# A change to a kernel

A Trainium2 kernel in Tile. Each change is traced through the code before it is run; then its result is given, and at the end why.

## The inputs

From the reference program:

~~~python
kernel_name = 'mk_adj_resnorm_d2_adj_256_610800'
def setup_inputs(seed: int = 0):
    np.random.seed(seed)
    _w = jnp.asarray
    def _rec_inputs():
        import jax
        import jax.numpy as jnp
        _gk = jax.random.key(seed)
        x = -0.0005207 + 1.001 * jax.random.normal(jax.random.fold_in(_gk, 1), (8, 2048, 256), jnp.float32)
        _a = jax.random.bernoulli(jax.random.fold_in(_gk, 2), 0.0078125, (2048, 2048))
        _a = jnp.logical_or(_a, jnp.swapaxes(_a, -1, -2))
        _a = jnp.logical_or(_a, jnp.eye(2048, dtype=bool))
        adj = _a.astype(jnp.int32)
        return x, adj
    x, adj = _rec_inputs()
    def _L0_gnn_setup():
        import jax, jax.numpy as jnp
        import numpy as np
        import math
        CHUNK = 256
        NUM_HEADS = 4
        EPS = 1e-05
        key = jax.random.key(seed)
        ks = jax.random.split(key, 12)
        B, N, F = (4, 2048, 256)
        x = jax.random.normal(ks[0], (B, N, F), dtype=jnp.float32)
        adj_matrix = jax.random.randint(ks[1], (N, N), 0, 2, dtype=jnp.int32)
        s = 1.0 / math.sqrt(F)
        Wq = jax.random.normal(ks[2], (F, F), dtype=jnp.float32) * s
        bq = jnp.zeros((F,), dtype=jnp.float32)
        Wk = jax.random.normal(ks[3], (F, F), dtype=jnp.float32) * s
        bk = jnp.zeros((F,), dtype=jnp.float32)
        Wv = jax.random.normal(ks[4], (F, F), dtype=jnp.float32) * s
        bv = jnp.zeros((F,), dtype=jnp.float32)
        Wo = jax.random.normal(ks[5], (F, F), dtype=jnp.float32) * s
        bo = jnp.zeros((F,), dtype=jnp.float32)
        gamma = jnp.ones((F,), dtype=jnp.float32)
        beta = jnp.zeros((F,), dtype=jnp.float32)
        return {'x': x, 'adj_matrix': adj_matrix, 'Wq': Wq, 'bq': bq, 'Wk': Wk, 'bk': bk, 'Wv': Wv, 'bv': bv, 'Wo': Wo, 'bo': bo, 'gamma': gamma, 'beta': beta}
    _L0_gnn_all = _L0_gnn_setup()
    _L0_gnn_in = {k: v for k, v in _L0_gnn_all.items() if k in ('Wq', 'bq', 'Wk', 'bk', 'Wv', 'bv', 'Wo', 'bo', 'gamma', 'beta', )}
    del _L0_gnn_all
    def _L1_gnn_setup():
        import jax, jax.numpy as jnp
        import numpy as np
        B, N, IN_F = (8, 1024, 256)
        N_H, D_F = (4, 64)
        NEG_SLOPE = 0.2
        key = jax.random.key(seed)
        k1, k2, k3, k4 = jax.random.split(key, 4)
        h = jax.random.normal(k1, (B, N, IN_F), dtype=jnp.float32)
        adj = jax.random.randint(k2, (N, N), 0, 2, dtype=jnp.int32)
        W = jax.random.normal(k3, (IN_F, N_H * D_F), dtype=jnp.float32) * IN_F ** (-0.5)
        a = jax.random.normal(k4, (N_H, 2 * D_F), dtype=jnp.float32) * D_F ** (-0.5)
        return {'h': h, 'adj': adj, 'W': W, 'a': a}
    _L1_gnn_all = _L1_gnn_setup()
    _L1_gnn_in = {k: v for k, v in _L1_gnn_all.items() if k in ('W', 'a', )}
    del _L1_gnn_all
    return {
        "x": x,
        "adj": adj,
        "L0_gnn_Wq": _L0_gnn_in["Wq"],
        "L0_gnn_bq": _L0_gnn_in["bq"],
        "L0_gnn_Wk": _L0_gnn_in["Wk"],
        "L0_gnn_bk": _L0_gnn_in["bk"],
        "L0_gnn_Wv": _L0_gnn_in["Wv"],
        "L0_gnn_bv": _L0_gnn_in["bv"],
        "L0_gnn_Wo": _L0_gnn_in["Wo"],
        "L0_gnn_bo": _L0_gnn_in["bo"],
        "L0_gnn_gamma": _L0_gnn_in["gamma"],
        "L0_gnn_beta": _L0_gnn_in["beta"],
        "L1_gnn_W": _L1_gnn_in["W"],
        "L1_gnn_a": _L1_gnn_in["a"],
    }
~~~

## The kernel

This version passes the check below. Parts that the changes do not touch are left out, as marked.

~~~python
from contextlib import ExitStack
import concourse.bass as bass
import concourse.tile as tile
from concourse import mybir
from concourse.masks import make_identity
from concourse._compat import with_exitstack
F32 = mybir.dt.float32
BF16 = mybir.dt.bfloat16
I32 = mybir.dt.int32
I8 = mybir.dt.int8
U8 = mybir.dt.uint8
AF = mybir.ActivationFunctionType
ALU = mybir.AluOpType
AX = mybir.AxisListType
P = 128
CH = 512
# ... lines 17 to 36 left out
):
    nc = tc.nc
    B, N, F = x.shape
    H, D = a_src.shape
    NT = N // P
    NCH = N // CH
    KC = F // P
    HP = H // 2
    D1 = D + 1
    EPS = 1e-5
    SLOPE = 0.2
    CHUNK = 256
    NK = N // CHUNK
    KT = CHUNK // P
    QT = CH // P
# ... lines 52 to 54 left out
    assert D == 64 and KC == HP and 2 * D == P and sum(BANKS) == NT
    SQ = 32
    QS = HP * NK
    SLOTS = NCH * QS
    UNITS = [(m, h) for m in range(len(BANKS)) for h in range(H)]
# ... lines 60 to 81 stand in the diff
                mybir.EngineType.PE,
                mybir.EngineType.Activation,
                mybir.EngineType.DVE,
                mybir.EngineType.Pool,
                mybir.EngineType.SP,
            }
# ... lines 88 to 96 stand in the diff
    vaug = big.tile([P, NT, H, D1], F32, tag="vaug", name="vaug")
    clipD = [tc.dram_tile([P, NT, CH], I8, name=f"clipD{q}") for q in range(NCH)]
    edgeD = [tc.dram_tile([P, NT, n * P], U8, name=f"edgeD{m}") for m, n in enumerate(BANKS)]
    rowD = tc.dram_tile([B, H, N], F32, name="rowD")
    x1D = tc.dram_tile([B, N, F], F32, name="x1D")
    ctxD = tc.dram_tile([B, N, F], F32, name="ctxD")
# ... lines 103 to 106 left out
    def weights(ap, name):
        t = consts.tile([P, KC, F], F32, tag=name, name=name)
        nc.scalar.dma_start(out=t, in_=ap.rearrange("(c p) f -> p c f", p=P))
        return t
    def column(ap, name):
        t = consts.tile([P, KC], F32, tag=name, name=name)
        nc.scalar.dma_start(out=t, in_=ap.rearrange("(c p) -> p c", p=P))
        return t
    def row(ap, name):
        t = consts.tile([P, F], F32, tag=name, name=name)
# ... lines 117 to 121 left out
    wq_sb = weights(wqT, "wq_sb")
    bq_sb = column(bq, "bq_sb")
# ... lines 124 to 128 left out
    w1_sb = consts.tile([P, KC, F + 2 * H], F32, tag="w1_sb", name="w1_sb")
    nc.scalar.dma_start(out=w1_sb[:, :, :F], in_=w1.rearrange("(c p) f -> p c f", p=P))
    nhalf = consts.tile([P, QT], F32, tag="nhalf", name="nhalf")
    nc.gpsimd.memset(nhalf, -0.5)
    nc.gpsimd.memset(vaug[:, :, :, D:D1], 1.0)
    aa = []
    for a in (a_src, a_dst):
        a_sb = small.tile([P, F], F32, tag="acc", name="a_sb")
        nc.scalar.dma_start(out=a_sb, in_=a.rearrange("h d -> (h d)").partition_broadcast(P))
        aa.append(a_sb)
    def finish_constants():
        for k, a_sb in enumerate(aa):
            for c in range(KC):
                wa = small.tile([P, F], F32, tag="ee", name="wa")
                nc.vector.tensor_mul(wa, w1_sb[:, c, :F], a_sb)
                nc.vector.tensor_reduce(
                    w1_sb[:, c, F + k * H : F + (k + 1) * H],
                    wa.rearrange("p (h d) -> p h d", h=H),
# ... lines 147 to 153 stand in the diff
                lhsT=bv_sb[:, c : c + 1].to_broadcast([P, P]),
                rhs=wo_sb[:, c, :],
                start=(c == 0),
                stop=(c == KC - 1),
            )
        nc.vector.scalar_tensor_tensor(
# ... lines 160 to 165 stand in the diff
            outgoing.pop(0)()
    class Masks:
        def __init__(self):
            self.pieces = [
                (QT * q + u, m) for q in range(NCH) for m in range(len(BANKS)) for u in range(QT)
            ]
            self.raw, self.bits, self.done = [], [], []
            self.next = 0
        def step(self):
            send()
            if self.next < len(self.pieces):
                t, m = self.pieces[self.next]
                n, j0 = BANKS[m], FIRST[m]
                araw = ep.tile([P, WIDE * P], I32, tag="e", name="araw")
                nc.sync.dma_start(
                    out=araw[:, : n * P], in_=adj[t * P : (t + 1) * P, j0 * P : (j0 + n) * P]
                )
                self.raw.append((t, m, araw))
                self.next += 1
            if self.bits:
                t, m, ab = self.bits.pop(0)
                self.turn(t, m, ab)
            if len(self.raw) > 2 or (self.raw and self.next == len(self.pieces)):
                t, m, araw = self.raw.pop(0)
                w = BANKS[m] * P
                ab = small.tile([P, WIDE * P], BF16, tag="hh", name="ab")
                nc.vector.tensor_scalar(ab[:, :w], araw[:, :w], 0, None, ALU.not_equal)
                self.bits.append((t, m, ab))
        def left(self):
# ... lines 195 to 201 stand in the diff
            nc.vector.tensor_scalar(clip[:, :n], pm[:, :n], 2 * CLIP, -CLIP, ALU.mult, ALU.add)
            edge = small.tile([P, WIDE, P], U8, tag="hp", name="edge")
            nc.scalar.copy(edge[:, :n], pm[:, :n])
            q, u = t // QT, t % QT
            mi = max(k for k in range(len(BANKS)) if FIRST[k] <= t)
            at = (t - FIRST[mi]) * P
            def stores():
                nc.sync.dma_start(
                    out=clipD[q][:, j0 : j0 + n, u * P : (u + 1) * P], in_=clip[:, :n]
                )
                nc.sync.dma_start(out=edgeD[mi][:, j0 : j0 + n, at : at + P], in_=edge[:, :n])
            outgoing.append(stores)
    def by_node(dram, b, g):
        return dram[b, g * CH : (g + 1) * CH, :].rearrange("(t p) f -> p t f", p=P)
    def load_x(b, g, name):
        t = blocks.tile([P, QT, F], F32, tag="xb", name=name)
        nc.sync.dma_start(out=t, in_=by_node(x, b, g))
        return t
    def load_squares(dst, src):
        for c in range(src.shape[1] // P):
# ... lines 222 to 228 left out
        t = blocks.tile([P, KC, CH], F32, tag="xb", name=name)
        load_squares(t, dram[b, g * CH : (g + 1) * CH, :])
        return t
    def turned(t, name):
        dst = blocks.tile([P, KC, CH], F32, tag="xT", name=name)
        nc.vector.transpose(dst.rearrange("p c n -> p (c n)"), t.rearrange("p c n -> p (c n)"))
        return dst
    def transposed(src, name, copy=nc.scalar.copy):
        dst = blocks.tile([P, KC, CH], F32, tag="xT", name=name)
        pt = two_banks([P, KC, CH], "pt")
        for c in range(KC):
            for k in range(QT):
                nc.tensor.transpose(
                    pt[:, c, k * P : (k + 1) * P], src[:, k, c * P : (c + 1) * P], identf
                )
        copy(dst, pt)
        return dst
    def project(b, g):
        cols = slice(g * CH, (g + 1) * CH)
        st = {}
        def load():
            st["x"] = load_turned(x, b, g, "xp") if b else load_x(b, g, "xp")
        def turn():
            if b:
# ... lines 253 to 268 stand in the diff
                        stop=(kc == KC - 1),
# ... lines 270 to 276 stand in the diff
            for u in range(QT):
                for kc in range(KC):
                    nc.tensor.matmul(
                        pv[:, u, :],
                        lhsT=st["xT"][:, kc, u * P : (u + 1) * P],
                        rhs=wv_sb[:, kc, :],
                        start=(kc == 0),
                        stop=(kc == KC - 1),
                    )
            nc.scalar.copy(
                vaug[:, QT * g : QT * (g + 1), :, :D],
                pv.rearrange("p t (h d) -> p t h d", h=H),
            )
        return [
            load,
# ... lines 292 to 298 stand in the diff
    def load_slab(s):
        q, hp, c = where[s]
# ... lines 301 to 309 stand in the diff
            t = KT * c + u
            ps = two_banks([P, 2, CH], "ps")
            for k in range(2):
                rows = slice(k * D, (k + 1) * D)
                nc.tensor.matmul(
                    ps[:, k, :],
                    lhsT=kT[rows, hp, t * P : (t + 1) * P],
                    rhs=qT[rows, hp, cols],
                    start=True,
# ... lines 319 to 324 stand in the diff
            nc.vector.scalar_tensor_tensor(
                pr,
                pss[u],
                -CLIP,
                slab[:, u, :].unsqueeze(1).to_broadcast([P, 2, CH]),
# ... lines 330 to 332 left out
            probs[s].append(pr)
    def exps(s, u):
        pr = probs[s][u]
        nc.scalar.activation(pr, pr, AF.Exp, scale=0.125)
    def product(s, k, alone):
        q, hp, c = where[s]
        if k == 0:
            raws[s] = small.tile([P, 2, QT, D1], F32, tag="raw", name="raw")
        pool, tag = (psL, "psL") if alone and k else (psC, "psC")
        pc = pool.tile([P, QT, D1], F32, tag=tag, name="pc")
        for i in range(QT):
            for u in range(KT):
                for z in range(2):
                    nc.tensor.matmul(
                        pc[z * D : (z + 1) * D, i, :],
                        lhsT=probs[s][u][:, k, i * P + z * D : i * P + (z + 1) * D],
                        rhs=vaug[:, KT * c + u, 2 * hp + k, :],
                        start=(u == 0),
                        stop=(u == KT - 1),
                    )
        nc.scalar.copy(raws[s][:, k], pc)
    def normalize(s):
        q, hp, c = where[s]
        raw = raws.pop(s)
        del probs[s]
        rd = small.tile([P, 2, QT, 1], F32, tag="rd", name="rd")
        nc.vector.reciprocal(rd, raw[:, :, :, D:D1])
        if c == 0:
            accs[q, hp] = small.tile([P, QT, 2, D], F32, tag="acc", name="acc")
        accv = accs[q, hp].rearrange("p t k d -> p k t d")
        part = accv
        if c:
            part = small.tile([P, 2, QT, D], F32, tag="part", name="part", bufs=1)
        nc.gpsimd.tensor_mul(part, raw[:, :, :, :D], rd.to_broadcast([P, 2, QT, D]))
        if c:
            nc.gpsimd.tensor_add(accv, accv, part)
    sums = {}
    def send_context(b, q, hp):
        acc = accs.pop((q, hp))
        cols = slice(hp * P, (hp + 1) * P)
        nc.scalar.dma_start(
            out=by_node(ctxD, b, q)[:, :, cols], in_=acc.rearrange("p t k d -> p t (k d)")
        )
    def load_context(b, q, hp):
        t = small.tile([P, 1, CH], F32, tag="ctx", name="ctx", bufs=1)
        load_squares(t, ctxD[b, q * CH : (q + 1) * CH, hp * P : (hp + 1) * P])
        sums[q, hp] = t
    def turn_context(q, hp):
# ... lines 381 to 387 stand in the diff
            )
        nc.scalar.copy(qT[:, hp, q * CH : (q + 1) * CH], pt)
    class Norm:
        def __init__(self, src, name):
            self.src, self.name = src, name
            self.mv = small.tile([P, QT, 2], F32, tag="mv", name="mv_" + name)
        def stats(self, ks):
            sts = []
            for k in ks:
                st = small.tile([P, 6], F32, tag="st", name="st_" + self.name, bufs=4)
                nc.vector.bn_stats(st, self.src[:, k, :])
                sts.append(st)
            for k, st in zip(ks, sts):
                nc.vector.bn_aggr(self.mv[:, k, :], st)
            if ks[-1] == QT - 1:
                self.rs = small.tile([P, QT], F32, tag="rs", name="rs_" + self.name)
                self.off = small.tile([P, QT], F32, tag="off", name="off_" + self.name)
                nc.vector.tensor_scalar(self.rs, self.mv[:, :, 1], EPS, None, ALU.add)
                nc.vector.tensor_scalar(self.off, self.mv[:, :, 0], -1.0, None, ALU.mult)
                nc.gpsimd.tensor_tensor(self.rs, self.rs, nhalf, ALU.pow)
                nc.gpsimd.tensor_mul(self.off, self.off, self.rs)
        def apply(self, dst):
            for k in range(QT):
                nc.scalar.activation(
                    dst[:, k, :],
                    self.src[:, k, :],
                    AF.Identity,
                    bias=self.off[:, k : k + 1],
                    scale=self.rs[:, k : k + 1],
                )
    class Between:
# ... lines 419 to 425 stand in the diff
        def shift(self):
            row = beta_sb.unsqueeze(1).to_broadcast([P, QT, F])
            nc.vector.tensor_add(self.r, self.r, row)
        def output(self, us):
            n = len(us)
# ... lines 431 to 437 stand in the diff
                    nc.tensor.matmul(
                        po[:, k, :],
                        lhsT=qT[:, c, t * P : (t + 1) * P],
                        rhs=wo_sb[:, c, :],
                        start=(c == 0),
                        stop=(c == KC - 1),
                    )
            self.po = po
        def add(self, us):
            here = slice(us[0], us[0] + len(us))
            nc.vector.tensor_add(self.y[:, here, :], self.po, self.r[:, here, :])
            if us[0] == 0:
                self.a = Norm(self.y, "a")
        def scale(self):
            row = gamma_sb.unsqueeze(1).to_broadcast([P, QT, F])
# ... lines 453 to 456 left out
        def finish(self):
            self.b2.apply(self.y)
            nc.scalar.dma_start(out=by_node(x1D, self.b, self.g), in_=self.y)
        def load(self):
            self.t = load_turned(x1D, self.b, self.g, "x1t")
        def turn(self):
            self.x1T = turned(self.t, "x1T")
        def turn_all(self):
            self.x1T = transposed(self.y, "x1T")
# ... lines 466 to 472 stand in the diff
                for c in range(KC):
                    nc.tensor.matmul(
                        pw[:, k, : F + 2 * H],
                        lhsT=self.x1T[:, c, u * P : (u + 1) * P],
                        rhs=w1_sb[:, c, :],
                        start=(c == 0),
                        stop=(c == KC - 1),
                    )
            nc.scalar.copy(
                self.waug[:, t : t + n, :, :D],
                pw[:, :, :F].rearrange("p k (h d) -> p k h d", h=H),
            )
# ... lines 485 to 513 stand in the diff
        topb = top.unsqueeze(2).to_broadcast([P, H, NT])
        ed = small.tile([P, H, NT], F32, tag="ed", name="ed", bufs=1)
        gd = small.tile([P, H, NT], F32, tag="gd", name="gd")
# ... lines 517 to 528 stand in the diff
                rhs=identf[:H, :H],
                start=True,
                stop=True,
            )
            nc.vector.tensor_copy(top, pb[:, :H])
            nc.vector.tensor_add(s, s, topb)
            nc.vector.tensor_scalar(s, s, FAR, None, ALU.min)
            nc.scalar.activation(s, s, AF.Exp, scale=1.0 - SLOPE)
            nc.vector.tensor_sub(d, d, topb)
            nc.vector.tensor_scalar(d, d, -FAR, None, ALU.max)
# ... lines 539 to 545 stand in the diff
            nc.scalar.dma_start(out=rowD[b].rearrange("h (t p) -> (h t) p", p=P), in_=flat)
            nc.gpsimd.tensor_copy(waug[:, :, :, D], ed.rearrange("p h t -> p t h"))
            for h in range(H):
                nc.gpsimd.tensor_mul(
                    waug[:, :, h, :D],
                    waug[:, :, h, :D],
                    ed[:, h, :].unsqueeze(2).to_broadcast([P, NT, D]),
                )
        return gd, [most, spread, rows]
    class Layer1:
        def __init__(self, b, gd, waug):
# ... lines 557 to 559 left out
            self.tail = []
# ... lines 561 to 563 left out
        def load_row(self, n):
            if n < len(UNITS):
                m, h = UNITS[n]
                srow = small.tile([P, WIDE * P], F32, tag="srow", name="srow")
# ... lines 568 to 572 left out
        def load_edge(self, k):
            n, jg = k // (NT // JG), k % (NT // JG)
            if n < len(UNITS):
                m, _ = UNITS[n]
# ... lines 577 to 582 left out
        def make(self):
# ... lines 584 to 604 left out
        def use(self):
            k = self.used
            n, j = k // NT, k % NT
            m, h = UNITS[n]
            if j == 0:
                self.pa = psL.tile([P, CH], F32, tag="psL", name="pa")
            e = self.e.pop(k)
            for i in range(BANKS[m]):
                for z in range(2):
                    nc.tensor.matmul(
                        self.pa[z * D : (z + 1) * D, i * D1 : (i + 1) * D1],
                        lhsT=e[:, i * P + z * D : i * P + (z + 1) * D],
                        rhs=self.waug[:, j, h, :],
                        start=(j == 0 and i == 0),
                        stop=(j == NT - 1 and i == BANKS[m] - 1),
                        skip_group_check=True,
                    )
# ... lines 622 to 627 stand in the diff
                    self.tail.pop(0)
# ... lines 629 to 647 stand in the diff
                ee,
                1.0,
                hp,
# ... lines 651 to 656 stand in the diff
                self.make()
                self.use()
    class Close:
        def __init__(self, b, g):
            self.b, self.g = b, g
            self.h = h1[:, QT * g : QT * (g + 1), :]
            self.x = blocks.tile([P, QT, F], F32, tag="xb", name="x1g")
            nc.sync.dma_start(out=self.x, in_=by_node(x1D, b, g))
        def add(self):
# ... lines 666 to 674 stand in the diff
        def do(self, s, beside=True, behind=True):
            for g, step in self.table.get(s, ()):
                if step == "load" and behind:
                    self.of[g] = Close(self.b, g)
                elif step == "finish" and behind:
                    self.of[g].finish()
                elif step == "add" and beside:
                    self.of[g].add()
                elif step == "stats" and beside:
                    self.of[g].n.stats((0, 1, 2, 3))
    masks = Masks()
    groups = [project(0, g) for g in range(NCH)]
    groups[0][0]()
    groups[1][0]()
    for _ in range(2):
        masks.step()
    groups[0][1]()
    for g in range(NCH):
        _, _, keys, values, queries = groups[g]
        keys()
        masks.step()
        values()
        masks.step()
        if g + 1 < NCH:
            groups[g + 1][1]()
        if g + 2 < NCH:
            groups[g + 2][0]()
        queries()
        masks.step()
        if g == 1:
            finish_constants()
    CLOSING = {
        -1: [(0, "load")],
        0: [(0, "add"), (1, "load")],
        1: [(0, "stats")],
        2: [(0, "finish")],
        3: [(1, "add"), (2, "load")],
        4: [(1, "stats")],
        5: [(1, "finish")],
        7: [(2, "add"), (3, "load")],
        8: [(2, "stats")],
        10: [(2, "finish")],
        11: [(3, "add")],
        12: [(3, "stats")],
        13: [(3, "finish")],
    }
    CLOSING_ALONE = {
        -1: [(0, "load"), (1, "load")],
        1: [(0, "add")],
        2: [(0, "stats"), (1, "add")],
        3: [(1, "stats")],
        4: [(0, "finish"), (2, "load")],
        5: [(1, "finish"), (3, "load")],
        7: [(2, "add")],
        8: [(2, "stats"), (3, "add")],
        9: [(3, "stats")],
        10: [(2, "finish")],
        11: [(3, "finish")],
    }
    ENDING = {
        25: [(0, "load")],
        28: [(0, "add")],
        29: [(0, "stats")],
        31: [(0, "finish")],
        46: [(1, "load")],
        49: [(1, "add")],
        50: [(1, "stats")],
        52: [(1, "finish")],
        SLOTS - 1: [(2, "load"), (3, "load")],
        SLOTS: [(2, "add"), (2, "stats"), (3, "add"), (3, "stats"), (2, "finish"), (3, "finish")],
    }
    lower = None
    for b in range(B):
# ... lines 748 to 825 stand in the diff
        def ctx():
            context(NCH - 1, 1)
        steps = [
            lambda: group.bias(),
            lambda: group.output(every),
            lambda: group.add(every),
            lambda: (group.shift(), group.a.stats(every)),
            lambda: group.a.apply(group.y),
            lambda: (group.scale(), group.again(), group.b2.stats(every)),
            lambda: group.finish(),
            lambda: group.turn_all(),
            lambda: group.values((0, 1)),
            lambda: group.values((2, 3)),
        ]
# ... lines 840 to 858 stand in the diff
            piece()
        send()
        lower = Layer1(b, gd, waug)
    closing, ending = Closing(B - 2, CLOSING_ALONE), Closing(B - 1, ENDING)
    closing.do(-1)
    for _ in range(STEP):
        lower.make()
    for s in range(SLOTS + 1):
        send()
        if s < SLOTS:
            lower.step()
        else:
            lower.rest(4)
        closing.do(s)
        ending.do(s)
    send()
def kernel(**inputs):
# ... lines 876 to 880 left out
    D = pick("L1_gnn_a").shape[1] // 2
# ... lines 882 to 911 left out
~~~

## The check

Each version is built for the chip and then run in the instruction-level simulator with its race detector on. The run must end, and the outputs must be finite and agree with the reference within bounds. A version can fail by a data race, a semaphore race, a deadlock, NaN or inf, wrong values, a read of memory that it has not written, or a refusal by the build. The simulator fills memory that was never written with NaN and refuses most reads of bytes that still belong to an earlier tile. Tile gives a tile its slot at its first write; tiles of one tag take their slots in the order in which the code first writes them, while other ready work may be reordered; a deadlock over slots is found when the kernel is built. The race detector takes semaphore waits and drains, with what follows from them, as order. Queue order serves between TensorE's matmuls and transposes, except in the row-tile case below; on another engine it does not order a compute instruction's write after an earlier compute instruction's read, whatever the distance. It also counts as data races, when nothing orders them, two engines on one PSUM bank and 32-partition quadrant, reads included; two matmuls from different row tiles of one tiling mode into one bank and quadrant; and two Pool instructions in which different Q7 cores both read or both write the same 16 partitions, the cores being counted from each operand's start partition. A wait on an engine's compute instruction covers its earlier compute instructions. Most reads of SBUF or PSUM bytes last written under another tensor's name are refused, padding included.

## Change 1, to the kernel above

~~~diff
--- before.py
+++ after.py
@@ -60,22 +60,23 @@
     FIRST = [sum(BANKS[:m]) for m in range(len(BANKS))]
     TILES = len(UNITS) * NT
     STEP = TILES // SLOTS
-    LATE = 14
+    LATE = 16
     WIDE = max(BANKS)
-    JG = 4
-    assert TILES == STEP * SLOTS and NT % JG == 0
+    JG = 2
+    PART = 2
+    assert TILES == STEP * SLOTS == 3 * PART * SLOTS // 2 and NT % JG == 0
+    assert LATE * STEP % NT == 0 and LATE % 2 == 0
     consts = ctx.enter_context(tc.tile_pool(name="consts", bufs=1))
     big = ctx.enter_context(tc.tile_pool(name="big", bufs=1))
-    prp = ctx.enter_context(tc.tile_pool(name="prp", bufs=4))
+    prp = ctx.enter_context(tc.tile_pool(name="prp", bufs=6))
     ep = ctx.enter_context(tc.tile_pool(name="ep", bufs=4))
     slabs = ctx.enter_context(tc.tile_pool(name="slabs", bufs=4))
-    edges = ctx.enter_context(tc.tile_pool(name="edges", bufs=3))
+    edges = ctx.enter_context(tc.tile_pool(name="edges", bufs=4))
     blocks = ctx.enter_context(tc.tile_pool(name="blocks", bufs=2))
     small = ctx.enter_context(tc.tile_pool(name="small", bufs=2))
     psA = ctx.enter_context(tc.tile_pool(name="psA", bufs=1, space=bass.MemoryType.PSUM))
     psC = ctx.enter_context(tc.tile_pool(name="psC", bufs=1, space=bass.MemoryType.PSUM))
-    psL = ctx.enter_context(tc.tile_pool(name="psL", bufs=2, space=bass.MemoryType.PSUM))
-    psM = ctx.enter_context(tc.tile_pool(name="psM", bufs=1, space=bass.MemoryType.PSUM))
+    psL = ctx.enter_context(tc.tile_pool(name="psL", bufs=1, space=bass.MemoryType.PSUM))
     ctx.enter_context(
         tc.manual_schedule(
             engines={
@@ -88,9 +89,9 @@
         )
     )
     turn_of = [0]
-    def two_banks(shape, name):
-        turn_of[0] ^= 1
-        return psA.tile(shape, F32, tag=f"psA{turn_of[0]}", name=name)
+    def two_banks(shape, name, dtype=F32):
+        turn_of[0] = (turn_of[0] + 1) % 3
+        return psA.tile(shape, dtype, tag=f"psA{turn_of[0]}", name=name)
     qT = big.tile([P, KC, N], F32, tag="qT", name="qT")
     kT = big.tile([P, KC, N], F32, tag="kT", name="kT")
     h1 = big.tile([P, NT, F], F32, tag="h1", name="h1")
@@ -147,7 +148,7 @@
                     AX.X,
                     ALU.add,
                 )
-        pb0 = psM.tile([P, CH], F32, tag="psM", name="pb0")
+        pb0 = two_banks([P, CH], "pb0")
         for c in range(KC):
             nc.tensor.matmul(
                 pb0[:, :F],
@@ -160,6 +161,7 @@
             bo_sb, pb0[:, :F], float(NK), bo_sb, op0=ALU.mult, op1=ALU.add
         )
         nc.vector.tensor_sub(beta_sb, beta_sb, bo_sb)
+    every = tuple(range(QT))
     outgoing = []
     def send():
         while outgoing:
@@ -195,7 +197,7 @@
             return self.next < len(self.pieces) or self.raw or self.bits
         def turn(self, t, m, ab):
             n, j0 = BANKS[m], FIRST[m]
-            pm = psL.tile([P, WIDE, P], BF16, tag="psL", name="pm")
+            pm = two_banks([P, WIDE, P], "pm", BF16)
             for k in range(n):
                 nc.tensor.transpose(pm[:, k, :], ab[:, k * P : (k + 1) * P], identb)
             clip = small.tile([P, WIDE, P], I8, tag="ee", name="clip")
@@ -253,16 +255,12 @@
                 st["xT"] = turned(st["x"], "xT")
             else:
                 st["xT"] = transposed(st["x"], "xT", nc.vector.tensor_copy)
-        def linear(dst, w, bias, apart=False):
-            if apart:
-                pps = [psL.tile([P, CH], F32, tag="psL", name="pp") for _ in range(KC)]
-            else:
-                pp = two_banks([P, KC, CH], "pp")
-                pps = [pp[:, c, :] for c in range(KC)]
+        def linear(dst, w, bias):
+            pp = two_banks([P, KC, CH], "pp")
             for c in range(KC):
                 for kc in range(KC):
                     nc.tensor.matmul(
-                        pps[c],
+                        pp[:, c, :],
                         lhsT=w[:, kc, c * P : (c + 1) * P],
                         rhs=st["xT"][:, kc, :],
                         start=(kc == 0),
@@ -270,7 +268,7 @@
                     )
             for c in range(KC):
                 nc.scalar.activation(
-                    dst[:, c, cols], pps[c], AF.Identity, bias=bias[:, c : c + 1]
+                    dst[:, c, cols], pp[:, c, :], AF.Identity, bias=bias[:, c : c + 1]
                 )
         def values():
             pv = two_banks([P, QT, F], "pv")
@@ -292,7 +290,7 @@
             turn,
             lambda: linear(kT, wk_sb, bk_sb),
             values,
-            lambda: linear(qT, wq_sb, bq_sb, b > 0 and g == NCH - 1),
+            lambda: linear(qT, wq_sb, bq_sb),
         ]
     where = [(s // QS, s % QS // NK, s % NK) for s in range(SLOTS)]
     slab_of, probs, raws, accs = {}, {}, {}, {}
@@ -301,9 +299,9 @@
         slab = slabs.tile([P, KT, CH], I8, tag="slab", name="slab")
         nc.sync.dma_start(out=slab, in_=clipD[q][:, KT * c : KT * (c + 1), :])
         slab_of[s] = slab
+    scored = {}
     def scores(s):
         q, hp, c = where[s]
-        slab = slab_of.pop(s)
         cols = slice(q * CH, (q + 1) * CH)
         pss = []
         for u in range(KT):
@@ -319,6 +317,9 @@
                     stop=True,
                 )
             pss.append(ps)
+        scored[s] = pss
+    def clip(s):
+        pss, slab = scored.pop(s), slab_of.pop(s)
         probs[s] = []
         for u in range(KT):
             pr = prp.tile([P, 2, CH], F32, tag="pr", name="pr")
@@ -381,7 +382,7 @@
         nc.vector.transpose(qT[:, hp, q * CH : (q + 1) * CH], sums.pop((q, hp))[:, 0, :])
     def context(q, hp):
         acc = accs.pop((q, hp))
-        pt = psM.tile([P, CH], F32, tag="psM", name="pt")
+        pt = two_banks([P, CH], "pt")
         for i in range(QT):
             nc.tensor.transpose(
                 pt[:, i * P : (i + 1) * P], acc[:, i].rearrange("p k d -> p (k d)"), identf
@@ -419,7 +420,7 @@
         def __init__(self, b, g, sd, waug):
             self.b, self.g, self.sd, self.waug = b, g, sd, waug
             self.r = load_x(b, g, "xg")
-            self.y = blocks.tile([P, QT, F], F32, tag="y", name="y")
+            self.y = blocks.tile([P, QT, F], F32, tag="y", name="y", bufs=1)
         def bias(self):
             row = bo_sb.unsqueeze(1).to_broadcast([P, QT, F])
             nc.vector.tensor_add(self.r, self.r, row)
@@ -431,7 +432,7 @@
             if n == QT:
                 po = two_banks([P, QT, F], "po")
             else:
-                po = psM.tile([P, 2, F], F32, tag="psM", name="po")
+                po = two_banks([P, 2, F], "po")
             for k, u in enumerate(us):
                 t = QT * self.g + u
                 for c in range(KC):
@@ -466,7 +467,7 @@
         def values(self, us):
             n, t = len(us), QT * self.g + us[0]
             if n == 1:
-                pw = psM.tile([P, 1, CH], F32, tag="psM", name="pw")
+                pw = two_banks([P, 1, CH], "pw")
             else:
                 pw = two_banks([P, 2, CH], "pw")
             for k, u in enumerate(us):
@@ -485,29 +486,24 @@
             nc.scalar.copy(
                 self.sd[:, :, t : t + n], pw[:, :, F : F + 2 * H].rearrange("p k x -> p x k")
             )
-    AHEAD = {12: lambda o: o.load()}
+    FIRST_OF = {4: lambda o: o.add(every)}
     BESIDE = {
         1: [lambda o: o.bias()],
-        4: [lambda o: o.add((0, 1))],
-        5: [lambda o: o.add((2, 3)), lambda o: o.a.stats((0, 1))],
+        5: [lambda o: o.a.stats((0, 1))],
         6: [lambda o: o.a.stats((2, 3)), lambda o: o.shift()],
         8: [lambda o: o.scale()],
         9: [lambda o: o.again(), lambda o: o.b2.stats((0, 1))],
         10: [lambda o: o.b2.stats((2, 3))],
-        14: [lambda o: o.turn()],
+        15: [lambda o: o.turn()],
     }
     BEHIND = {
-        3: lambda o: o.output((0, 1)),
-        4: lambda o: o.output((2, 3)),
+        3: lambda o: o.output(every),
         7: lambda o: o.a.apply(o.y),
         11: lambda o: o.finish(),
-        14: lambda o: o.values((0,)),
-        15: lambda o: o.values((1,)),
+        13: lambda o: o.load(),
+        15: lambda o: o.values((0, 1)),
     }
-    BESIDE_0 = {i: steps for i, steps in BESIDE.items() if i != 14} | {15: BESIDE[14]}
-    BEHIND_0 = {i: step for i, step in BEHIND.items() if i != 14} | {15: BEHIND[14]}
-    AFTER_0 = {i: lambda o, i=i: o.values((i + 1,)) for i in range(3)}
-    AFTER = {0: lambda o: o.values((2,)), 1: lambda o: o.values((3,))}
+    AFTER = {1: lambda o: o.values((2, 3))}
     def factors(b, sd, waug):
         s, d = sd[:, :H, :], sd[:, H:, :]
         top = small.tile([P, H], F32, tag="top", name="top")
@@ -517,12 +513,12 @@
         st = {}
         def most():
             nc.vector.tensor_reduce(top, d, AX.X, ALU.max)
-            pt = psM.tile([P, CH], F32, tag="psM", name="pt")
+            pt = two_banks([P, CH], "pt")
             nc.tensor.transpose(pt[:H, :P], top, identf)
             st["most"] = small.tile([H, 1], F32, tag="most", name="most")
             nc.vector.tensor_reduce(st["most"], pt[:H, :P], AX.X, ALU.max)
         def spread():
-            pb = psM.tile([P, CH], F32, tag="psM", name="pb")
+            pb = two_banks([P, CH], "pb")
             nc.tensor.matmul(
                 pb[:, :H],
                 lhsT=st["most"].to_broadcast([H, P]),
@@ -539,7 +535,7 @@
             nc.scalar.activation(ed, d, AF.Exp)
             nc.scalar.activation(gd, d, AF.Exp, scale=SLOPE - 1.0)
         def rows():
-            pr = psM.tile([P, CH], F32, tag="psM", name="pr1")
+            pr = two_banks([P, CH], "pr1")
             nc.tensor.transpose(pr[: H * NT, :P], s.rearrange("p h t -> p (h t)"), identf)
             flat = small.tile([H * NT, P], F32, tag="flat", name="flat", bufs=1)
             nc.scalar.copy(flat, pr[: H * NT, :P])
@@ -622,6 +618,7 @@
             self.used += 1
             if j == NT - 1:
                 self.tail.append(self.close(n, self.pa))
+                next(self.tail[-1])
         def rest(self, steps):
             for _ in range(steps):
                 if self.tail and next(self.tail[0], None) is None:
@@ -629,19 +626,20 @@
         def close(self, u, pa):
             m, h = UNITS[u]
             n = BANKS[m]
-            pav = pa[:, : n * D1].rearrange("p (k d) -> p k d", k=n)
+            hh = small.tile([P, n, D1], F32, tag="hh", name="hh")
+            nc.scalar.copy(hh, pa[:, : n * D1].rearrange("p (k d) -> p k d", k=n))
+            yield 1
             dn = small.tile([P, n, 1], F32, tag="dn", name="dn")
-            nc.vector.tensor_scalar(dn, pav[:, :, D:D1], 1e-30, None, ALU.max)
+            nc.vector.tensor_scalar(dn, hh[:, :, D:D1], 1e-30, None, ALU.max)
             nc.vector.reciprocal(dn, dn)
             yield 1
-            hh = small.tile([P, n, D], F32, tag="hh", name="hh")
             for k in range(n):
-                nc.scalar.activation(hh[:, k, :], pav[:, k, :D], AF.Copy, scale=dn[:, k, :])
+                nc.scalar.activation(hh[:, k, :D], hh[:, k, :D], AF.Copy, scale=dn[:, k, :])
             yield 1
             ee = small.tile([P, n, D], F32, tag="ee", name="ee")
-            nc.scalar.activation(ee, hh, AF.Exp)
+            nc.scalar.activation(ee, hh[:, :, :D], AF.Exp)
             hp = small.tile([P, n, D], F32, tag="hp", name="hp")
-            nc.scalar.activation(hp, hh, AF.Relu)
+            nc.scalar.activation(hp, hh[:, :, :D], AF.Relu)
             yield 1
             nc.vector.scalar_tensor_tensor(
                 h1[:, FIRST[m] : FIRST[m] + n, h * D : (h + 1) * D],
@@ -651,6 +649,12 @@
                 op0=ALU.min,
                 op1=ALU.add,
             )
+        def part(self, ahead):
+            self.rest(1)
+            for _ in range(ahead):
+                self.make()
+            for _ in range(PART):
+                self.use()
         def step(self):
             self.rest(1)
             for _ in range(STEP):
@@ -666,9 +670,10 @@
             nc.vector.tensor_add(self.h, self.h, self.x)
             self.n = Norm(self.h, "c")
         def finish(self):
-            o = blocks.tile([P, QT, F], F32, tag="y", name="o")
-            self.n.apply(o)
-            outgoing.append(lambda: nc.sync.dma_start(out=by_node(out, self.b, self.g), in_=o))
+            self.n.apply(self.x)
+            outgoing.append(
+                lambda: nc.sync.dma_start(out=by_node(out, self.b, self.g), in_=self.x)
+            )
     class Closing:
         def __init__(self, b, table):
             self.b, self.table, self.of = b, table, {}
@@ -748,78 +753,106 @@
         waug = blocks.tile([P, NT, H, D1], F32, tag="waug", name="waug")
         sd = small.tile([P, 2 * H, NT], F32, tag="sd", name="sd", bufs=1)
         if b == 0:
-            for s in range(3):
+            for s in range(4):
                 load_slab(s)
-            scores(0)
-            for u in range(KT):
-                exps(0, u)
+            for s in range(2):
+                scores(s)
+                clip(s)
+                for u in range(KT):
+                    exps(s, u)
         if lower:
-            for _ in range(STEP):
+            for _ in range(PART):
                 lower.make()
         closing = Closing(b - 2, CLOSING) if b > 1 else None
         if closing:
             closing.do(-1)
         group = None
-        beside, behind, after = (BESIDE, BEHIND, AFTER) if b else (BESIDE_0, BEHIND_0, AFTER_0)
-        for s in range(SLOTS):
+        for s in range(0, SLOTS, 2):
             q, hp, c = where[s]
             i = s % QS
+            more = s + 2 < SLOTS
+            alone = not lower or (b + 1 == B and s >= SLOTS - LATE)
             send()
-            if s + 3 < SLOTS:
-                load_slab(s + 3)
+            for k in (4, 5):
+                if s + k < SLOTS:
+                    load_slab(s + k)
             if i == 0:
                 before = group
                 group = Between(b, q - 1, sd, waug) if q else None
+            if s == SLOTS - 4 and b + 1 < B:
+                turns = [project(b + 1, g) for g in range(NCH)]
+                turns[0].pop(0)()
+            if s:
+                normalize(s - 1)
+            if group and i in FIRST_OF:
+                FIRST_OF[i](group)
+            def others(s):
+                i = s % QS
+                if i == 3 and q:
+                    turn_context(q - 1, 1)
+                if i == QS // 2 + 3:
+                    turn_context(q, 0)
+                if group:
+                    for step in BESIDE.get(i, ()):
+                        step(group)
+                elif closing:
+                    closing.do(s, behind=False)
+            def layer1(ahead):
+                if not lower:
+                    if ahead and masks.left():
+                        masks.step()
+                elif not alone:
+                    lower.part(ahead * PART)
+            if more:
+                scores(s + 2)
+                scores(s + 3)
+                clip(s + 2)
+            elif b + 1 < B:
+                turns[0].pop(0)()
+            others(s)
+            product(s, 0, alone)
+            if more:
+                for u in range(KT):
+                    exps(s + 2, u)
+            layer1(2)
+            product(s, 1, alone)
+            if i == 0 and q:
+                send_context(b, q - 1, 1)
+            if i == QS // 2:
+                send_context(b, q, 0)
+            if not lower:
+                normalize(s)
+                if more:
+                    clip(s + 3)
+                others(s + 1)
+            layer1(0)
+            if lower:
+                normalize(s)
+                if more:
+                    clip(s + 3)
+                others(s + 1)
+            product(s + 1, 0, alone)
+            if more:
+                for u in range(KT):
+                    exps(s + 3, u)
+            layer1(1)
+            product(s + 1, 1, alone)
+            for i in (i, i + 1):
+                if before and i in AFTER:
+                    AFTER[i](before)
+                if group and i in BEHIND:
+                    BEHIND[i](group)
+                elif closing and not q:
+                    closing.do(s - s % QS + i, beside=False)
             if i == 1 and q:
                 load_context(b, q - 1, 1)
             if i == QS // 2 + 1:
                 load_context(b, q, 0)
-            if group and i in AHEAD:
-                AHEAD[i](group)
-            if s == SLOTS - 3 and b + 1 < B:
-                turns = [project(b + 1, g) for g in range(NCH)]
-                turns[0].pop(0)()
-            if s:
-                normalize(s - 1)
-            if s + 1 < SLOTS:
-                scores(s + 1)
-            if s == SLOTS - 1 and b + 1 < B:
-                turns[0].pop(0)()
-            if i == 3 and q:
-                turn_context(q - 1, 1)
-            if i == QS // 2 + 3:
-                turn_context(q, 0)
-            if group:
-                for step in beside.get(i, ()):
-                    step(group)
-            elif closing:
-                closing.do(s, behind=False)
-            product(s, 0, not lower)
-            if s + 1 < SLOTS:
-                for u in range(KT):
-                    exps(s + 1, u)
-            if lower:
-                if b + 1 < B or s < SLOTS - LATE:
-                    lower.step()
-            elif masks.left():
-                masks.step()
-            product(s, 1, not lower)
-            if before and i in after:
-                after[i](before)
-            if i == 0 and q:
-                send_context(b, q - 1, 1)
-            if i == QS // 2:
-                send_context(b, q, 0)
-            if group and i in behind:
-                behind[i](group)
-            elif closing and not q:
-                closing.do(s, beside=False)
         normalize(SLOTS - 1)
         send()
         before = group
         gd, fs = factors(b, sd, waug)
         group = None
-        every = tuple(range(QT))
         def begin():
             nonlocal group
             group = Between(b, NCH - 1, sd, waug)
@@ -840,19 +873,19 @@
         if b + 1 < B:
             (k0, v0, q0), (l1, t1, k1, v1, q1), (l2, t2, k2, v2, q2), (l3, t3, k3, v3, q3) = turns
             rest = [lambda: lower.rest(1)] if lower else []
-            first = [] if b else [lambda: before.values((1,))]
-            order = [begin, *rest, l1, *rest, *first, lambda: before.values((2, 3))]
-            order += [*rest, ctx, *rest, k0]
+            order = [begin, *rest, l1, *rest, lambda: before.values((2, 3)), *rest, ctx, *rest, k0]
             order += [steps[0], t1, steps[1], v0, steps[2], steps[3], l2, k1, steps[4], q0]
             order += [steps[5], v1, t2, l3, steps[6], q1, steps[7], k2, steps[8], steps[9], t3, v2]
-            order += [lambda: [load_slab(s) for s in range(3)], fs[0], q2, fs[1], k3, fs[2], v3]
-            order += [lambda: scores(0), q3, lambda: [exps(0, u) for u in range(KT)]]
+            order += [lambda: [load_slab(s) for s in range(4)], fs[0], q2, fs[1], k3, fs[2], v3]
+            order += [lambda: scores(0), lambda: clip(0), q3]
+            order += [lambda: [exps(0, u) for u in range(KT)], lambda: scores(1), lambda: clip(1)]
+            order += [lambda: [exps(1, u) for u in range(KT)]]
         else:
             step = lower.step
             order = [begin, lambda: before.values((2, 3)), steps[0], step, ctx, step, steps[1], step]
             order += [steps[2], step, steps[3], step, steps[4], step, steps[5], step, steps[6], step]
             order += [steps[7], step, steps[8], step, steps[9], step, fs[0], step, fs[1], step, fs[2]]
-            order += [step, lambda: lower.rest(4)]
+            order += [step, step, step, lambda: lower.rest(4)]
             assert sum(p is step for p in order) == LATE
         for piece in order:
             send()
~~~

### Trace

1. The diff, hunk by hunk.
- Constants: `LATE` 14→16, `JG` 4→2, new `PART = 2`, `prp` 4→6 bufs, `edges` 3→4, `psL` 2→1, `psM` removed.
- `two_banks`: three tags psA0 to psA2, with a dtype argument.
- `pb0`, `pm`, `pt`, `pb`, `pr1`, `po` and `pw` move to `two_banks`; `linear` loses `apart`.
- `scores` is split into `scores` and `clip`, passing tiles through `scored`.
- `y` in `Between` gets `bufs=1`; the step tables are rewritten.
- `use` runs the first stage of `close`, which copies `pa` to `hh`; `part` is new.
- `Close.finish` writes `self.x` in place of a new `o` under tag "y", and the output DMA reads `self.x`.
- The slot loop goes by pairs; the layer boundary order and the last batch's order change.

2. Numbers. N=2048 gives NT=16, NCH=4, NK=8 and KC=HP=2, so QS=16 and SLOTS=64. The kernel's own assert needs TILES = 3·64 = 192, which means 12 units and STEP=3. The new assert gives 3·2·64/2 = 192, which holds. LATE·STEP = 48 = 3·16, a whole number of units.

3. PSUM banks. A score tile `[P, 2, CH]` F32 is 4 KiB, two banks. Three tags of one buffer take six banks. `pc` is 4·65·4 = 1040 bytes, one bank; `psL` takes one. The total is eight, exactly what the Trainium skill's page on PSUM gives per partition. `pm` in BF16 is written by full 128-column transposes, so every pair fills an aligned word. The banks fit.

4. Do `scores(s + 2)` and `scores(s + 3)` lock up on three tags? They make four tiles, with tags such as 1, 2, 0, 1. The fourth waits for the read of the first by `clip(s + 2)`. That read is on VectorE and needs only the first tile, a slab loaded earlier and a `pr` slot. At that point `pr` holds s, s+1 and s+2, two tiles each: six of six. Earlier VectorE work is the reciprocal of `normalize(s - 1)` and, at i=4, `add(every)`, whose `po` was written at i=3 in the previous pair. PE therefore moves on. `clip(s + 3)` needs the `pr` of s, freed by `product(s, 1)`, which stands earlier in the code. No cycle appears.

5. Does `lower.part(4)` overrun `ep`, with four slots? Two e tiles are live at entry and four are made, so the fifth and sixth wait for the two `use` calls. Those PE matmuls read e tiles already made and follow `product(s, 0)`, which needs the exps of the pair before and the `psC` slot that the pair before's copy frees. PE does not wait for the fifth tile there. Lines 584 to 604 are left out, so which engines stall is not visible, but no needed PE instruction is shown depending on them.

6. `psL` with one buffer: the next `pa` is first written at j=0 of the next unit. `next(self.tail[-1])` has already put the ScalarE copy of `pa` into `hh` in the code. For the last batch, `alone` begins at s=48, when 48 tiles remain and no unit is open. `product` may then take `psL`; its `pc` is read by the following copy. During the boundary order, `alone` products are over. This closes.

7. Names in the pair loop. `every` is now defined before use. `turns` is set at s=60 and its turn piece is popped at s=62, where `more` is false. `FIRST_OF` at i=4 reads `po` from `BEHIND[3]`. The `y` tag with one slot: the old group's last reads are at i=11 or in `turn_all`, while the new `y` is first written at i=4 of the next group or, for a batch's last group, in `steps[2]`, so it is free by then.

8. `Close`, first trips. The tile is `self.x = blocks.tile([P, QT, F], F32, tag="xb", name="x1g")`, in a pool with `bufs=2` and no override. Formerly `add` was its last reader, since `finish` wrote `o`. Now `self.n.apply(self.x)` writes it, and `nc.sync.dma_start(out=by_node(out, self.b, self.g), in_=self.x)` reads it. That DMA is not issued by `finish`; it is put in `outgoing` and issued at the next `send()`. So the slot is held until a `send()` after `finish`. Does any table load a third tile before that?

9. Run `CLOSING` for b=2 with q=0, where `group` is None.
- `closing.do(-1)`: load of x0, slot A.
- Pair s=0: `add` of 0; in the tail loop i=0 loads x1, slot B.
- Pair s=2: `send()` at the top with nothing to send. The tail loop runs i=2, then i=3. At i=2, `(0, "finish")` applies the norm to x0 and appends the store. At i=3, `(2, "load")` builds Close(0, 2), whose DMA on `nc.sync` is the first write of a third xb tile.
- Pair s=4: the next `send()` issues the store of x0.

10. Can another `send()` fall between those two? `self.of[g].finish()` and the next `closing.do` stand in one `for i in (i, i + 1)` body; `AFTER` and `BEHIND` do not run, since `before` and `group` are None. `masks.step`, which calls `send`, runs only without `lower`. So the load of x2 precedes the store of x0 in SP's code order.

11. Which slot may x2 take? Slot B holds x1, whose `add` is at i=3 and whose `finish` is at i=5. Slot A holds x0, whose last reader is that store. The load of x2 waits for the store of x0, and the store stands behind the load on the same SP queue. Neither can go. `manual_schedule` lists SP among its engines, which points to queue order being the written order; its definition is not printed, so a reordering of the store cannot be wholly excluded.

12. `CLOSING_ALONE` has the same shape: x0 and x1 are loaded at -1, then at 4 the list is `(0, "finish"), (2, "load")` inside one `do`. The load again precedes the `send()` of step 5, with both slots held. The fault thus occurs on two paths.

13. Remaining places, briefly. `hh` in place: the ScalarE copy from `hh` to `hh` covers identical elements, and the column D is read for `dn` one stage earlier. The SBUF total cannot be formed from the printed lines; `prp` grows by 8 KiB and `y` shrinks by 4 KiB.

14. Weighing. The PSUM, score and `psL` changes close. The in-place output keeps an xb slot past the next load, and the only instruction that frees it is queued behind that load. With SP in written order this is a certain cycle from b=2 on, and it is met when the slots are assigned at build. The forecast is a deadlock; the chief doubt is an unprinted freedom of the scheduler to move the store.

Verdict before the run: it deadlocks (chance of passing: 9 in 100).

### Result

The version deadlocked.

~~~text
DeadlockException: Deadlock detected!
Tile x1g_12729 (needed by I-12730, InstDMACopy from kernel.py::668) is waiting for a slot of tag 'xb' of pool 'blocks' (bufs=2); all of that tag's slots are held by x1g_12298, x1g_12517.
Tile ps_12981 (needed by I-12982, InstMatmult from kernel.py::312) is waiting for a slot of tag 'psA0' of pool 'psA' (bufs=1); all of that tag's slots are held by ps_12972.
If the tiles on a line above must be live at the same time, raise bufs= for their tag or give some of them another tag.
  line 941, in kernel: with tile.TileContext(nc) as tc:
~~~

## Trying a fix

Steps 9 to 11 found this: `x1g_12729` waits on tag `xb`, held by `x1g_12298` and `x1g_12517`. `ps_12981` follows: `clip(8)` needs a slab queued behind that load. Likely the same slip: slab 5, now loaded at s=0, precedes piece 11's store; a third early `masks.step()` supplies it.

~~~diff
--- before.py
+++ after.py
@@ -681,4 +681,5 @@
             for g, step in self.table.get(s, ()):
                 if step == "load" and behind:
+                    send()
                     self.of[g] = Close(self.b, g)
                 elif step == "finish" and behind:
@@ -692,5 +693,5 @@
     groups[0][0]()
     groups[1][0]()
-    for _ in range(2):
+    for _ in range(3):
         masks.step()
     groups[0][1]()
~~~

With `send()` before each `Close` load, x0's store precedes x2's load in both tables, so a slot is freed. Fifteen mask steps turn pieces 0 to 11 before the pair loop, and its first `send()` stores piece 11 ahead of slab 5. The new step adds no live tile beyond the former peak. The SBUF total and the left-out `make` remain unseen; another hidden fault in the later batches is the main risk. Chance of passing: 66 in 100.

The patched version passed the check.

The build now orders every batch and the check passes, so the cycle on `xb` is gone in `CLOSING` and `CLOSING_ALONE` alike; the patched version was not run on a chip. The patch cures the fault. It gives up the delay of x0's store, and in `CLOSING_ALONE` of x1's, whose `finish` also stands right before a load, at 5; SP meets each store before that load; loading later in both tables would also do. The extra `masks.step()` rests on the left-out `BANKS`, and no run tested it alone. What it guards against is not the same fault: a load of slab 5 ahead of piece 11's store would read bytes of `clipD` not yet written, and holds no slot in a cycle.

## Why change 1 failed

The deciding rule comes from the slot rule and the code: a load must not stand, on one queue, ahead of the deferred store that alone can free its slot. Before the change, `finish` wrote `o` under tag "y", and `add` was the last reader of `self.x`; a load of the next block waited only for VectorE, never for a later instruction on SP.

On a chip. The build stops while the instructions are being ordered, so no program exists and nothing reaches a chip.

The trace in hindsight. The forecast was right, by the real cause; steps 9 to 11 decided it. One statement did not hold in this run: step 4, "PE therefore moves on". The "slab loaded earlier" that `clip` needs was, by the pair s=6, itself queued on SP behind the x2 load. Step 2's 192 follows from the new assert alone; the old one holds for any multiple of 64. Step 4's "No cycle appears" is true of the score tiles alone: the patched version keeps the same four tiles on three tags. The first run settles step 11's doubt: the store was not moved ahead of the load, though `manual_schedule` is unprinted. Step 12's second path, `CLOSING_ALONE`, gave no message of its own, as the build stopped first; the patched version flushes there too. Step 5 rested on left-out lines in `make`; the patched version keeps `part` as it was and passes. The trace did not compare the slab loads, now moved ahead by pairs, with the mask stores.

To carry over. When a change makes an input tile double as the output buffer and its store is deferred to a later flush, list each load of that tag issued after the tile's own load and before the flush. Where `manual_schedule` keeps the queue in written order, a load on the same queue that needs the held slot must come after the flush.
